# A change to a kernel

A Trainium2 kernel in raw Bass. Each change is traced through the code before it is run; then its result is given, and at the end why.

## The inputs

The reference program's inputs, by name, type and shape:

~~~text
L0_attn_x: float32 [8, 512, 128]
L0_attn_Wq: float32 [128, 128]
L0_attn_bq: float32 [128]
L0_attn_Wk: float32 [128, 128]
L0_attn_bk: float32 [128]
L0_attn_Wv: float32 [128, 128]
L0_attn_bv: float32 [128]
L0_attn_Wo: float32 [128, 128]
L0_attn_bo: float32 [128]
L0_attn_Wq_lsr: float32 [16, 8, 32]
L0_attn_Wk_lsr: float32 [16, 8, 32]
L0_ffn_ln_w: float32 [128]
L0_ffn_ln_b: float32 [128]
L0_ffn_router_w: float32 [128, 8]
L0_ffn_gate_w: float32 [8, 128, 256]
L0_ffn_up_w: float32 [8, 128, 256]
L0_ffn_down_w: float32 [8, 256, 128]
L0_ffn_sh_gate: float32 [128, 256]
L0_ffn_sh_up: float32 [128, 256]
L0_ffn_sh_down: float32 [256, 128]
L0_c: float32 [8, 128]
L0_wmod: float32 [128, 768]
L1_attn_Wk: float32 [128, 128]
L1_attn_Wv: float32 [128, 128]
L1_attn_Wr: float32 [128, 128]
L1_attn_Wo: float32 [128, 128]
L1_attn_time_decay: float32 [128]
L1_attn_time_first: float32 [128]
L1_attn_time_mix_key: float32 [128]
L1_attn_time_mix_value: float32 [128]
L1_attn_time_mix_receptance: float32 [128]
L1_ffn_Win: float32 [128, 64]
L1_ffn_bin_: float32 [64]
L1_ffn_W1: float32 [64, 16]
L1_ffn_b1: float32 [64, 16]
L1_ffn_W2: float32 [64, 16]
L1_ffn_b2: float32 [64]
L1_ffn_Wout: float32 [64, 128]
L1_ffn_bout: float32 [128]
L1_c: float32 [8, 128]
L1_wmod: float32 [128, 768]
~~~

## The kernel

This version passes the check below. Parts that the changes do not touch are left out, as marked.

~~~python
from contextlib import ExitStack
import concourse.bass as bass
from concourse import mybir
F32 = mybir.dt.float32
BF16 = mybir.dt.bfloat16
ALU = mybir.AluOpType
ACT = mybir.ActivationFunctionType
AX_X = mybir.AxisListType.X
P = 128
D = 128
B, T = 8, 512
NB = T // P
H, DH, RANK = 16, 8, 32
HG = 4
NG = H // HG
# ... lines 16 to 20 left out
M, INNER = 64, 16
HP = INNER // 2
# ... lines 23 to 30 left out
SHIFT, SCALE1, GATE = 0, 1, 2
def wait(eng, sem, value):
    if not (isinstance(value, int) and value <= 0):
        eng.wait_ge(sem, value)
def wait_apart(eng, sem, value, passed):
    if isinstance(value, int):
        wait(eng, sem, value)
    else:
        eng.wait_ge(sem, value)
        eng.sem_inc(passed, 1)
# ... lines 41 to 43 left out
def build(nc, ctx, a, out):
# ... lines 45 to 48 left out
    ps = ctx.enter_context(nc.psum_tensor("ps", [P, 8, 512], F32))
# ... lines 50 to 54 left out
    mod = [sb(f"mod{l}", [D, 6, B]) for l in range(2)]
# ... lines 56 to 58 left out
    def col(name):
        i = NAMES.index(name)
        return vec[:, i:i + 1]
# ... lines 62 to 75 left out
    Wc = sb("Wc", [P, HP, D])
    w1p = sb("w1p", [P, HP])
    b1p = sb("b1p", [P, HP])
# ... lines 79 to 92 left out
def setup(nc, a, sb0, sem, ps, xT, ident, identb, neghalf, one_col, mod, col, WqP, WkP, WvT, WoT, gab,
          gu_w, down_w, shg_w, shu_w, shd_w, router_w, Wmix, WoR, Win2, Wc, w1p, b1p):
    with ExitStack() as c:
# ... lines 96 to 116 left out
        consts_ready, turned, folded, copied = sem("consts_ready"), sem("turned"), sem("folded"), sem("copied")
# ... lines 118 to 147 left out
        with nc.Block() as block:
# ... lines 149 to 201 left out
            def _(act):
# ... lines 203 to 207 left out
                act.activation(th[:].rearrange("p l b -> p (l b)"), ps[:, 0, 256:256 + 2 * B], ACT.Tanh,
                               scale=0.5).then_inc(tanh_ready, 1)
            @block.vector
            def _(dve):
# ... lines 212 to 219 left out
                dve.tensor_tensor(col("cst"), col("bout"), ps[:, 0, 302:303], ALU.add)
# ... lines 221 to 232 left out
                for k, m in enumerate(("mk", "mv", "mr")):
                    dve.tensor_scalar(omm[:, k:k + 1], col(m), -1.0, 1.0, ALU.mult, ALU.add).then_inc(td_ready, 1)
# ... lines 235 to 245 left out
                dve.tensor_tensor(col("bo2"), col("bo"), ps[:, 3, 0:1], ALU.add).then_inc(td_ready, 1)
                dve.wait_ge(folded, 3)
                for l in range(2):
                    dve.tensor_copy(mod[l][:].rearrange("p j b -> p (j b)"), ps[:, 4 + l, 0:6 * B]).then_inc(td_ready, 1)
                dve.wait_ge(td_ready, 15)
                for l in range(2):
                    for s in range(2):
# ... lines 253 to 255 left out
                        dve.tensor_scalar(gabs[:, l, s, :], g, -1.0, None, ALU.mult).then_inc(td_ready, 1)
# ... lines 257 to 264 left out
                for l in range(2):
                    for s in range(2):
                        dve.scalar_tensor_tensor(mod[l][:, 3 * s + GATE, :], gtmp[:, l, s, :], -1.0,
                                                 gabs[:, l, s, :], ALU.add, ALU.mult).then_inc(td_ready, 1)
# ... lines 269 to 272 left out
                dve.tensor_copy(col("bqP"), ps[:, 6, P:P + 1]).then_inc(td_ready, 1)
def attention(nc, a, sb, sem, ps, xT, ident, identb, neghalf, mod, col, WqP, WkP, WvT, WoT, gab):
    x_in = [sb(f"x_in{p}", [P, NB, D]) for p in range(2)]
    xn = sb("xn", [P, NB, D])
# ... lines 277 to 285 left out
    V = [sb(f"V{p}", [P, NB, D]) for p in range(2)]
# ... lines 287 to 318 left out
    passed = sem("a_passed")
# ... lines 320 to 334 left out
    with nc.Block() as block:
        @block.sync
        def _(sp):
            def load_x(b, par):
                if not isinstance(b, int) or b >= 2:
                    wait_apart(sp, xt_filled, b - 1, passed)
                    wait_apart(sp, xn_ready, b - 1, passed)
                wait(sp, x_loaded, 16 * b)
                sp.dma_start(x_in[par][:], a["L0_attn_x"][b].rearrange("(n p) f -> p n f", p=P)).then_inc(x_loaded, 16)
            def move_qk(b, par):
                wait_apart(sp, split_done, 2 * b + 2, passed)
                if not isinstance(b, int) or b >= 2:
                    wait_apart(sp, pv_done, NG * (b - 1), passed)
                else:
                    sp.wait_ge(init_done, INIT)
                wait(sp, qk_moved, QK_DMAS * b)
                for s in range(SLOTS):
                    rows = slice(DH * s, DH * (s + 1))
                    sp.dma_start(Qs[par][rows, :, :], part[:, 0, s // NPART, :]).then_inc(qk_moved, 16)
                    sp.dma_start(Ks[par][rows, :, :], part[:, 1, s % NPART, :]).then_inc(qk_moved, 16)
                sp.dma_start(Qs[par][MAX_ROW:MAX_ROW + NPART, :, :], zero48[:]).then_inc(qk_moved, 16)
            def move_nm(b, par):
                sp.wait_ge(nm_copied, b + 1)
                sp.dma_start(Qs[par][MAX_ROW:MAX_ROW + NPART, :, :], nmT[:]).then_inc(nm_moved, 16)
# ... lines 359 to 371 left out
        def _(pool):
# ... lines 373 to 379 left out
            pool.memset(xn[:, 0, :], 0.0).then_inc(mask_done, 1)
# ... lines 381 to 384 left out
            for h in range(2):
                pool.tensor_copy(maskT[:, h, :], xn[:, 0, :]).then_inc(mask_done, 1)
            def rstd_of(b):
                wait_apart(pool, stats_chain, 2 * NB * (b + 1), passed)
                pool.tensor_scalar(rstd[:], mv[:, :, 1], EPS, None, ALU.add).then_inc(pool_chain, 1)
# ... lines 390 to 397 left out
        def _(pe):
# ... lines 399 to 467 left out
            def groups(b, par, with1, with2):
                if with2:
                    wait_apart(pe, nm_moved, 16 * (b + 1), passed)
                if with1:
                    wait_apart(pe, qk_moved, QK_DMAS * (b + 2), passed)
# ... lines 473 to 543 left out
        def _(act):
            act.sem_inc(exp_done, RING)
            act.sem_inc(y_copied, 1)
            def one(b):
                return slice(b, b + 1) if isinstance(b, int) else bass.ds(b, 1)
            def copy_x(b):
                act.wait_ge(xt_filled, b + 1)
                act.activation(xT[:, b, :], X2[1], ACT.Identity, bias=gab[:, one(b)]).then_inc(xt_copied, 1)
            def copy_h(b):
                act.wait_ge(ht_filled, b + 1)
                wait(act, v_filled, b)
                act.activation(hT[:], A[0][:, 0, :], ACT.Identity, bias=mod[:, SHIFT, one(b)],
                               scale=mod[:, SCALE1, one(b)]).then_inc(ht_ready, 1)
            def split(b):
                act.wait_ge(qk_filled, b + 1)
                wait(act, qk_moved, QK_DMAS * b)
                for k, (bank, bias) in enumerate(((A[0][:, 1, :], "bqP"), (A[1][:, 0, :], "bkP"))):
                    act.activation(full[:, k, :], bank, ACT.Identity, bias=col(bias)).then_inc(full_ready, 1)
                    act.activation(part[:, k, 0, :], bank, ACT.Identity, bias=col(bias)).then_inc(full_ready, 1)
                for k in range(2):
                    act.wait_ge(rest_ready, 2 * b + k + 1)
                    act.activation(part[:, k, 1, :], rest[:, k, :], ACT.Copy).then_inc(part1_ready, 1)
            def groups(b, par):
                with act.Fori(0, NG) as g:
                    t = NG * b + g
                    act.activation(Vg[:, :, :, 0:DH],
                                   V[par][:, :, bass.ds(g * (HG * DH), HG * DH)].rearrange("p n (h d) -> p n h d", h=HG),
                                   ACT.Copy).then_inc(vg_ready, 1)
# ... lines 572 to 582 left out
                    act.activation(yT[:, g, :], Y, ACT.Copy).then_inc(y_copied, 1)
            def copy_maxima(b):
                act.wait_ge(nm_filled, b + 1)
                wait(act, nm_moved, 16 * b)
                act.activation(nmT[:], X2[0].bitcast(BF16)[0:NPART * H, 0:T], ACT.Copy).then_inc(nm_copied, 1)
            def copy_y(b):
                act.wait_ge(ynt_filled, b + 1)
                act.activation(ynT[:], C, ACT.Copy).then_inc(ynt_ready, 1)
# ... lines 591 to 613 left out
        def _(dve):
            dve.sem_inc(max_taken, RING)
            dve.sem_inc(x_done, 1)
# ... lines 617 to 626 left out
            def norm_stats(b, par):
# ... lines 628 to 631 left out
                wait(dve, pool_chain, 2 * b)
                wait_apart(dve, xn_ready, b, passed)
                for n in range(NB):
                    dve.bn_aggr(mv[:, n, :], stats[:, n, :]).then_inc(stats_chain, 1)
            def normalize(b, par):
                dve.wait_ge(pool_chain, 2 * b + 2)
                dve.wait_ge(stats_chain, 2 * NB * (b + 1))
                wait(dve, ht_filled, b)
                for n in range(NB):
                    last = dve.tensor_scalar(xn[:, n, :], x_in[par][:, n, :], mv[:, n, 0:1], rstd[:, n:n + 1],
                                             ALU.subtract, ALU.mult)
                last.then_inc(xn_ready, 1)
            def split(b, par):
                for k in range(2):
                    dve.wait_ge(full_ready, 4 * b + 2 * k + 2)
                    wait(dve, split_done, 2 * b)
# ... lines 648 to 669 left out
            def split_maxima(b, par):
                dve.wait_ge(max_taken, NG * N1 * (b + 1) + RING)
                wait(dve, nm_filled, b)
# ... lines 673 to 679 left out
            def divide(b):
                dve.wait_ge(yt_filled, b + 1)
                turned = ps[:, 0:NG, :].rearrange("p g (n h r) -> p g n h r", n=NB, h=HG)
                wait(dve, yn_ready, NB * b)
                for g in range(NG):
                    dve.reciprocal(rec[:, g, :, :], turned[:, g, :, :, DH]).then_inc(rec_ready, 1)
                dve.wait_ge(rec_ready, NG * (b + 1))
                wait(dve, ynt_filled, b)
                for n in range(NB):
                    dve.tensor_tensor(yn[:, n, :, :].rearrange("p (g h) d -> p g h d", g=NG), turned[:, :, n, :, 0:DH],
                                      rec[:, :, n, :].unsqueeze(3).to_broadcast([P, NG, HG, DH]),
                                      ALU.mult).then_inc(yn_ready, 1)
            def add_output(b):
                dve.wait_ge(o_filled, b + 1)
                one = slice(b, b + 1) if isinstance(b, int) else bass.ds(b, 1)
                dve.scalar_tensor_tensor(xT[:, b, :], Y, mod[:, GATE, one], xT[:, b, :],
                                         ALU.mult, ALU.add).then_inc(x_done, 1)
# ... lines 697 to 719 left out
def moe(nc, sb, sem, ps, xT, ident, neghalf, mod, col, gu_w, down_w, shg_w, shu_w, shd_w, router_w,
        hall, pos_i, sorted_out):
    FIRST = 3
# ... lines 723 to 725 left out
    xc = [sb(f"xc{p}", [D, T]) for p in range(2)]
    hT = [sb(f"hTm{p}", [D, T]) for p in range(2)]
    nT = [sb(f"nTm{p}", [D, T]) for p in range(2)]
    xn = [sb(f"xnm{k}", [P, NB, D]) for k in range(2)]
# ... lines 730 to 739 left out
    before = sb("before", [P, P])
# ... lines 741 to 767 left out
    PA, PB, PC, PD = (ps[:, k, :] for k in range(4))
# ... lines 769 to 775 left out
    xc_ready, h_ready, h_kept, n_ready = sem("m_xc_ready"), sem("m_h_ready"), sem("m_h_kept"), sem("m_n_ready")
    n_kept, rows_kept, logits_filled = sem("m_n_kept"), sem("m_rows_kept"), sem("m_logits")
    tokens_filled = [sem(f"m_tokens{k}") for k in range(2)]
    turned = [sem(f"m_turned{k}") for k in range(2)]
# ... lines 780 to 788 left out
    t_turned, t_hT, t_down, t_out = (sem(f"m_t_{k}") for k in ("turned", "hT", "down", "out"))
    passed = sem("m_passed")
    CONSTS = 11
    TOP_READY, HERE_READY, ROWS_READY, EXPERTS_READY = 1, 5, 19, 22
    def one(b):
        return slice(b, b + 1) if isinstance(b, int) else bass.ds(b, 1)
    def blocks(b):
        return slice(NB * b, NB * (b + 1)) if isinstance(b, int) else bass.ds(NB * b, NB)
    def late(b, n):
        return not isinstance(b, int) or b >= n
# ... lines 799 to 822 left out
    with nc.Block() as block:
        @block.sync
        def _(sp):
            sp.wait_ge(zero_ready, 1)
# ... lines 827 to 829 left out
            def store(t, k):
                half = (k // 2) % 2
                wait_apart(sp, t_out, t + 2, passed)
                if isinstance(t, int):
                    dst = sorted_out[t * P:(t + 2) * P, :]
                else:
                    dst = sorted_out[bass.ds(t * P, 2 * P), :]
                sp.dma_start(dst.rearrange("(n p) f -> p n f", p=P), tout[half][:]).then_inc(t_stored[half], 16)
            def step(t, k):
                if late(t, GROUP):
                    wait_apart(sp, t_hid, t - GROUP + 1, passed)
                src = sorted_in[t * P:(t + 1) * P, :] if isinstance(t, int) else sorted_in[bass.ds(t * P, P), :]
                sp.dma_start(tin[k][:], src).then_inc(t_loaded[k], 16)
                if k % 2 and late(t, GROUP + 1):
                    store(t - GROUP - 1, k - 1)
            sp.wait_ge(scattered, 16 * BLOCKS)
# ... lines 846 to 852 left out
            for half in range(2):
                sp.wait_ge(t_stored[half], 16 * (TILES // 4))
        @block.gpsimd
        def _(pool):
# ... lines 857 to 864 left out
            def rstd_of(k, b):
                pool.wait_ge(stats_chain[k], 2 * NB * (b + 1))
                if late(b, 1):
                    wait_apart(pool, xn_ready[k], b, passed)
                pool.tensor_scalar(rstd[k][:], mv[k][:, :, 1], EPS, None, ALU.add).then_inc(rstd_chain[k], 1)
                pool.wait_ge(rstd_chain[k], 2 * b + 1)
                pool.tensor_tensor(rstd[k][:], rstd[k][:], neghalf[:], ALU.pow).then_inc(rstd_chain[k], 1)
            def step(s, par, do_first, do_second):
                if do_first:
                    rstd_of(0, s + 1)
                if do_second:
                    rstd_of(1, s)
                    wait_apart(pool, xn_ready[1], s + 1, passed)
                    pool.tensor_copy(rows[:, blocks(s), 0:D], xn[1][:]).then_inc(rows_kept, 1)
                    wait_apart(pool, n_ready, s + 1, passed)
                    pool.tensor_copy(nall[:, s, :], nT[par][:]).then_inc(n_kept, 1)
# ... lines 881 to 900 left out
        def _(pe):
            cols = lambda n: slice(n * P, (n + 1) * P)
            def turn(bank, src, signal):
                for n in range(NB):
                    last = pe.transpose(bank[:, cols(n)], src(n), ident[:])
                last.then_inc(signal, 1)
            def step(s, par, do_first, do_second):
                new = 1 - par
                if do_first:
                    pe.wait_ge(xc_ready, s + 2)
                    wait(pe, xn_ready[0], s + 1)
                    turn(PA, lambda n: xc[new][:, cols(n)], tokens_filled[0])
                if do_second:
                    pe.wait_ge(h_ready, s + 1)
                    wait(pe, xn_ready[1], s)
                    turn(PC, lambda n: hT[par][:, cols(n)], tokens_filled[1])
                if do_first:
                    pe.wait_ge(xn_ready[0], s + 2)
                    wait(pe, h_ready, s + 1)
                    turn(PB, lambda n: xn[0][:, n, :], turned[0])
                if do_second:
                    pe.wait_ge(xn_ready[1], s + 1)
                    wait(pe, n_ready, s)
                    turn(PD, lambda n: xn[1][:, n, :], turned[1])
                    pe.wait_ge(n_ready, s + 1)
                    for n in range(NB):
                        last = pe.matmul(LOG[:, one(NB * s + n), :].rearrange("p o e -> p (o e)"),
                                         nT[par][:, cols(n)], router_w[:], start=True, stop=True,
                                         skip_group_check=True)
                    last.then_inc(logits_filled, 1)
# ... lines 931 to 938 left out
            def shared(b, par, do_up, do_down):
                for c in range(HC):
                    if do_up:
                        if late(b, 1):
                            pe.wait_ge(hid_ready, HC * (b - 1) + c + 1)
                        pe.matmul(G[c], shg_w[:, cols(c)], nall[:, b, :], start=True, stop=True)
                        pe.matmul(U[c], shu_w[:, cols(c)], nall[:, b, :], start=True, stop=True).then_inc(gu_filled, 1)
                if do_down:
                    if late(b, 2):
# ... lines 948 to 953 left out
            def turn_in(t, k):
# ... lines 955 to 957 left out
                if late(t, 2):
                    pe.wait_ge(t_n, t - 1)
                pe.transpose(TIN[two], tin[k][:, 0:D], ident[:]).then_inc(t_in, 1)
            def up(t, k, e):
                pe.wait_ge(t_n, t + 1)
                if late(t, 2):
                    pe.wait_ge(t_hid, t - 1)
                w = gu_w[:, one(e), :].rearrange("p o f -> p (o f)")
                pe.matmul(TGU[k % 2], tn[k % 2][:], w, start=True, stop=True).then_inc(t_gu, 1)
            def turn_hidden(t, k):
                two = k % 2
                pe.wait_ge(t_hid, t + 1)
                if late(t, 2):
                    pe.wait_ge(t_hT, t - 1)
                for c in range(HC):
                    last = pe.transpose(THT[two][:, cols(c)], thid[two][:, cols(c)], ident[:])
                last.then_inc(t_turned, 1)
            def down(t, k, e):
                two = k % 2
                pe.wait_ge(t_hT, t + 1)
                if late(t, 2):
                    pe.wait_ge(t_out, t - 1)
                for c in range(HC):
                    w = down_w[:, one(e), c, :].rearrange("p o f -> p (o f)")
# ... lines 982 to 1015 left out
        def _(act):
            def copy_x(b, par):
                if late(b, 2):
                    act.wait_ge(tokens_filled[0], b - 1)
                act.activation(xc[par][:], xT[:, b, :], ACT.Copy).then_inc(xc_ready, 1)
            def step(s, par, do_first, do_second):
                new = 1 - par
                if do_first:
                    if late(s, 1):
                        act.wait_ge(tokens_filled[1], s)
                    act.wait_ge(turned[0], s + 2)
                    if late(s, 1):
                        act.wait_ge(h_kept, s)
                    act.activation(hT[new][:], PB, ACT.Identity, bias=mod[:, FIRST + SHIFT, one(s + 1)],
                                   scale=mod[:, FIRST + SCALE1, one(s + 1)]).then_inc(h_ready, 1)
                if do_second:
                    if late(s, 2):
                        act.wait_ge(logits_filled, s - 1)
                        act.wait_ge(n_kept, s - 1)
                    act.wait_ge(turned[1], s + 1)
                    act.activation(nT[par][:], PD, ACT.Identity, bias=col("ln_b"), scale=col("ln_w")).then_inc(n_ready, 1)
                if do_first:
                    act.wait_ge(h_ready, s + 2)
                    act.activation(hall[:, s + 1, :], hT[new][:], ACT.Copy).then_inc(h_kept, 1)
                    if not isinstance(s, int) or 0 <= s < B - 2:
                        copy_x(s + 2, par)
# ... lines 1042 to 1045 left out
            act.activation(th_top[:], top[:], ACT.Tanh, scale=0.5).then_inc(th_ready, 1)
            def shared(b, par, do_up, do_down):
                for c in range(HC if do_up else 0):
                    act.wait_ge(gu_filled, HC * b + c + 1)
                    if late(b, 1):
                        act.wait_ge(silu_ready, HC * (b - 1) + c + 1)
                    act.activation(th[c][:], G[c], ACT.Tanh, scale=0.5).then_inc(tanh_ready, 1)
            shared_steps(act, shared)
            def n_of(t, k):
                two = k % 2
                act.wait_ge(t_in, t + 1)
                if late(t, 2):
                    act.wait_ge(t_gu, t - 1)
                act.activation(tn[two][:], TIN[two], ACT.Identity, bias=col("ln_b"), scale=col("ln_w")).then_inc(t_n, 1)
            def tanh_of(t, k):
                two = k % 2
                act.wait_ge(t_gu, t + 1)
                if late(t, 2):
                    act.wait_ge(t_sil, t - 1)
                act.activation(tth[two][:], TGU[two][:, 0:HID], ACT.Tanh, scale=tin[k][:, D:D + 1]).then_inc(t_th, 1)
            def hidden_of(t, k):
                two = k % 2
                act.wait_ge(t_turned, t + 1)
                if late(t, 2):
                    act.wait_ge(t_down, t - 1)
                act.activation(thT[two][:].rearrange("p c n -> p (c n)"), THT[two], ACT.Copy).then_inc(t_hT, 1)
# ... lines 1072 to 1082 left out
        def _(dve):
# ... lines 1084 to 1088 left out
            def norm_stats(k, b):
                dve.wait_ge(tokens_filled[k], b + 1)
                bank = (PA, PC)[k]
# ... lines 1092 to 1094 left out
                wait(dve, rstd_chain[k], 2 * b)
                wait_apart(dve, xn_ready[k], b, passed)
                for m in range(NB):
                    dve.bn_aggr(mv[k][:, m, :], stats[k][:, m, :]).then_inc(stats_chain[k], 1)
            def normalize(k, b):
                bank = (PA, PC)[k]
                dve.wait_ge(rstd_chain[k], 2 * b + 2)
                dve.wait_ge(stats_chain[k], 2 * NB * (b + 1))
                wait(dve, turned[k], b)
                if k == 1:
                    wait(dve, rows_kept, b)
                for m in range(NB):
                    last = dve.tensor_scalar(xn[k][:, m, :], bank[:, m * P:(m + 1) * P], mv[k][:, m, 0:1],
                                             rstd[k][:, m:m + 1], ALU.subtract, ALU.mult)
                last.then_inc(xn_ready[k], 1)
            def step(s, par, do_first, do_second):
                if do_first:
                    norm_stats(0, s + 1)
                if do_second:
                    norm_stats(1, s)
                if do_first:
                    normalize(0, s + 1)
                if do_second:
                    normalize(1, s)
# ... lines 1119 to 1126 left out
            link(dve.tensor_tensor(key[:], key[:], prio[:], ALU.mult))
# ... lines 1128 to 1131 left out
            link(dve.tensor_scalar(rows[:, :, D], th_top[:], 0.25, 0.25, ALU.mult, ALU.add))
            link(dve.scalar_tensor_tensor(rows[:, :, D + 1], rows[:, :, D], 2.0, rows[:, :, D], ALU.mult, ALU.mult))
# ... lines 1134 to 1136 left out
            link(dve.tensor_tensor_scan(sums[:, 1:], totals[:].rearrange("p e n -> p (e n)"), none[:], 0.0,
                                        ALU.add, ALU.add))
# ... lines 1139 to 1142 left out
            link(dve.tensor_reduce(etiles[:], over[:], AX_X, ALU.add))
            link(dve.tensor_tensor_scan(first[:, 1:], etiles[:], none[:, 0:E], 0.0, ALU.add, ALU.add))
            link(dve.scalar_tensor_tensor(shift[:], first[:, 0:E], float(P), starts[:, :, 0], ALU.mult, ALU.subtract))
            dve.wait_ge(counted, 2)
            link(dve.tensor_tensor(place[:], RANKS.rearrange("p (n e) -> p n e", e=E),
                                   starts.rearrange("p e n -> p n e"), ALU.add))
            link(dve.tensor_tensor(place[:], place[:], shift[:].unsqueeze(1).to_broadcast([P, BLOCKS, E]), ALU.add))
            link(dve.tensor_tensor(place[:], place[:], here[:], ALU.mult))
            link(dve.tensor_reduce(pos[:], place[:], AX_X, ALU.add))
# ... lines 1152 to 1154 left out
            link(dve.tensor_reduce(expert[:], later[:], AX_X, ALU.add))
            link(dve.tensor_copy(expert_i[:], expert[:]))
            def shared(b, par, do_up, do_down):
                for c in range(HC if do_up else 0):
                    dve.wait_ge(tanh_ready, HC * b + c + 1)
                    dve.scalar_tensor_tensor(sil[c][:], th[c][:], 1.0, G[c], ALU.add, ALU.mult).then_inc(silu_ready, 1)
                    dve.wait_ge(silu_ready, HC * b + c + 1)
                    if late(b, 2):
                        dve.wait_ge(down_done, b - 1)
                    dve.scalar_tensor_tensor(hid[par][:, c, :], sil[c][:], 0.5, U[c], ALU.mult,
                                             ALU.mult).then_inc(hid_ready, 1)
                if do_down:
                    dve.wait_ge(down_done, b)
                    dve.tensor_tensor(hall[:, b - 1, :], hall[:, b - 1, :], OUT, ALU.add).then_inc(shared_added, 1)
            dve.wait_ge(h_kept, B)
            shared_steps(dve, shared)
            def hidden(t, k):
                two = k % 2
                dve.wait_ge(t_th, t + 1)
                dve.scalar_tensor_tensor(tsil[two][:], tth[two][:], 1.0, TGU[two][:, 0:HID], ALU.add,
                                         ALU.mult).then_inc(t_sil, 1)
                dve.wait_ge(t_sil, t + 1)
                if late(t, 2):
                    dve.wait_ge(t_turned, t - 1)
                dve.scalar_tensor_tensor(thid[two][:], tsil[two][:], tin[k][:, D + 1:D + 2], TGU[two][:, HID:],
                                         ALU.mult, ALU.mult).then_inc(t_hid, 1)
            def output(t, k, i):
                half, two = (k // 2) % 2, k % 2
                dve.wait_ge(t_down, t + 1)
                if two == 0 and late(t, 4):
                    dve.wait_ge(t_stored[half], 16 * (GROUP // 4 * i + k // 4))
                dve.tensor_copy(tout[half][:, two, :], TY[two]).then_inc(t_out, 1)
            def tile(t, k, i):
                if not (isinstance(t, int) and t + 1 >= TILES):
                    hidden(t + 1, (k + 1) % GROUP)
                if late(t, 1):
# ... lines 1191 to 1194 left out
def mixing(nc, out, sb, sem, ps, xT, ident, neghalf, mod0, mod, col, Wmix, WoR, Win2, Wc, w1p, b1p, hall, pos_i,
           sorted_out):
    GATE0 = 3 + GATE
    back = [sb(f"back{p}", [P, NB, D]) for p in range(2)]
    total = sb("total", [D, T])
    xc = [sb(f"xc_t{p}", [D, T]) for p in range(2)]
    hp = sb("hp", [D, T + 1])
    xm = [sb(f"xm{p}", [D, T]) for p in range(2)]
    xn = [sb(f"xnt{k}", [P, NB, D]) for k in range(2)]
# ... lines 1204 to 1220 left out
    h2 = sb("h2", [D, T])
    units = sb("s_mlp", [P, T])
    RR = 4
    r = [sb(f"relu{k}", [P, T]) for k in range(RR)]
    mlp = sb("mlp", [D, T])
    xo = sb("xo", [D, T])
    y_out = [sb(f"y_out{p}", [P, NB, D]) for p in range(2)]
    PA, PB, K, V, R, S, O, O2 = (ps[:, k, :] for k in range(8))
    NORM_IN = (PA, O)
    init_done, init_dve = sem("t_init"), sem("t_init_dve")
    fetched = [sem(f"t_fetched{p}") for p in range(2)]
    back_turned, total_ready, xc_ready = sem("t_back_turned"), sem("t_total"), sem("t_xc")
    tokens_filled = [sem(f"t_tokens{k}") for k in range(2)]
    turned = [sem(f"t_turned{k}") for k in range(2)]
    stats_chain = [sem(f"t_stats{k}") for k in range(2)]
    rstd_chain = [sem(f"t_rstd{k}") for k in range(2)]
    xn_ready = [sem(f"t_xn{k}") for k in range(2)]
    h_ready = [sem(f"t_h{k}") for k in range(2)]
    kvr_filled, th_ready, scan_chain, ex_ready = sem("t_kvr"), sem("t_thr"), sem("t_chain"), sem("t_ex")
    pool_done, y_ready, o_filled, xm_ready = sem("t_pool"), sem("t_y"), sem("t_o"), sem("t_xm")
    s_filled, s_ready, relu_ready, relu_used = sem("t_s_filled"), sem("t_s"), sem("t_relu"), sem("t_relu_used")
    mlp_chain, xo_turned, yo_ready, stored = sem("t_mlp"), sem("t_xo_turned"), sem("t_yo"), sem("t_stored")
    passed = sem("t_passed")
    MX, ARG1, MO, ARG3, DEN, E2V, NUM, N2, DENOM, REC, NUMER, RY = range(1, 13)
# ... lines 1245 to 1250 stand in the diff
    def one(b):
        return slice(b, b + 1) if isinstance(b, int) else bass.ds(b, 1)
# ... lines 1253 to 1276 stand in the diff
                if b >= 2:
                    pool.wait_ge(back_turned, b - 1)
                for n in range(NB):
                    pool.indirect_dma_start(back[b % 2][:, n, :], None, sorted_out,
                                            bass.IndirectOffsetOnAxis(pos_i[:, NB * b + n:NB * b + n + 1], 0)
                                            ).then_inc(fetched[b % 2], 16)
            fetch(0)
            pool.memset(hp[:, 0:1], 0.0).then_inc(init_done, 1)
            pool.memset(mx[:, 0:1], TINY_MX).then_inc(init_done, 1)
            pool.memset(num[:, 0:1], 0.0).then_inc(init_done, 1)
            pool.memset(den[:, 0:1], 0.0).then_inc(init_done, 1)
            def rstd_of(k, b):
                pool.wait_ge(stats_chain[k], 2 * NB * (b + 1))
                wait(pool, xn_ready[k], b)
                pool.tensor_scalar(rstd[k][:], mv[k][:, :, 1], EPS, None, ALU.add).then_inc(rstd_chain[k], 1)
                pool.tensor_scalar(nmean[k][:], mv[k][:, :, 0], -1.0, None, ALU.mult).then_inc(rstd_chain[k], 1)
                pool.wait_ge(rstd_chain[k], RSTEPS * b + 1)
                pool.tensor_tensor(rstd[k][:], rstd[k][:], neghalf[:], ALU.pow).then_inc(rstd_chain[k], 1)
# ... lines 1295 to 1307 stand in the diff
                    pool.wait_ge(scan_chain, CH * s + DEN)
                    pool.tensor_tensor(d1[:], ex[:, 2, :], den[:, before], ALU.mult).then_inc(pool_done, 1)
                    pool.wait_ge(scan_chain, CH * s + NUM)
                    pool.tensor_tensor(n1[:], ex[:, 2, :], num[:, before], ALU.mult).then_inc(pool_done, 1)
                if front:
                    rstd_of(0, s + 1)
                if s + 2 < B:
                    fetch(s + 2)
        @block.tensor
        def _(pe):
            def cols(n):
                return slice(n * P, (n + 1) * P)
            def turn(bank, src, signal):
# ... lines 1321 to 1351 stand in the diff
                    turn(PB, lambda n: xn[0][:, n, :], turned[0])
                    pe.wait_ge(h_ready[0], s + 2)
                    if mix:
                        pe.wait_ge(scan_chain, CH * s + N2)
                        pe.wait_ge(th_ready, s + 1)
# ... lines 1357 to 1373 stand in the diff
        def _(act):
            def normalize(k, b):
                act.wait_ge(rstd_chain[k], RSTEPS * (b + 1))
                wait(act, turned[k], b)
                for n in range(NB):
# ... lines 1379 to 1391 stand in the diff
                    act.wait_ge(pool_done, PCH * s + ARG0)
                    act.activation(ex[:, 0, :], arg[:, 0, :], ACT.Exp, bias=col("ntd")).then_inc(ex_ready, 1)
# ... lines 1394 to 1430 stand in the diff
            dve.memset(mo[:], 1.0).then_inc(init_dve, 1)
            dve.wait_ge(init_dve, 1)
            dve.tensor_scalar(tdB[:], mo[:], col("ntd"), None, ALU.mult).then_inc(init_dve, 1)
            dve.wait_ge(init_dve, 2)
            dve.wait_ge(init_done, 4)
            def norm_stats(k, b):
                dve.wait_ge(tokens_filled[k], b + 1)
                for n in range(NB):
                    dve.bn_stats(stats[k][:, n, :], NORM_IN[k][:, n * P:(n + 1) * P]).then_inc(stats_chain[k], 1)
                dve.wait_ge(stats_chain[k], 2 * NB * b + NB)
# ... lines 1441 to 1447 stand in the diff
                    dve.wait_ge(scan_chain, CH * s + n)
                if mix:
                    dve.wait_ge(kvr_filled, 3 * s + 3)
                    wait(dve, pool_done, PCH * s)
                    link(dve.tensor_tensor_scan(mx[:, now], tdB[:], K, TINY_MX, ALU.add, ALU.max))
                    after(MX)
                    wait(dve, ex_ready, EXPS * s)
                    link(dve.tensor_tensor(arg[:, 1, :], K, mx[:, now], ALU.subtract))
# ... lines 1456 to 1462 stand in the diff
                    if late(s, 1):
                        dve.wait_ge(tokens_filled[0], s)
                    dve.tensor_tensor(total[:], hall[:, s + 1, :], PA, ALU.add).then_inc(total_ready, 1)
                    dve.wait_ge(total_ready, s + 2)
                    dve.scalar_tensor_tensor(xc[1 - par][:], total[:], mod0[:, GATE0, one(s + 1)], xT[:, s + 1, :],
                                             ALU.mult, ALU.add).then_inc(xc_ready, 1)
                if mix:
                    dve.wait_ge(ex_ready, EXPS * s + 2)
                    link(dve.tensor_tensor_scan(den[:, now], ex[:, 0, :], ex[:, 1, :], 0.0, ALU.mult, ALU.add))
                    link(dve.tensor_tensor(e2v[:], ex[:, 1, :], V, ALU.mult))
                    after(E2V)
                    link(dve.tensor_tensor_scan(num[:, now], ex[:, 0, :], e2v[:], 0.0, ALU.mult, ALU.add))
                    dve.wait_ge(ex_ready, EXPS * s + 3)
# ... lines 1476 to 1481 stand in the diff
                    after(DENOM)
                    link(dve.reciprocal(recd[:], denom[:]))
                    dve.wait_ge(pool_done, PCH * s + N1)
                    link(dve.tensor_tensor(numer[:], n1[:], n2[:], ALU.add))
                    after(NUMER)
                    dve.wait_ge(th_ready, s + 1)
                    link(dve.scalar_tensor_tensor(ry[:], thr[:], 1.0, numer[:], ALU.add, ALU.mult))
# ... lines 1489 to 1503 stand in the diff
_INS = ["L0_attn_x", "L0_attn_Wq", "L0_attn_bq", "L0_attn_Wk", "L0_attn_bk", "L0_attn_Wv", "L0_attn_bv",
        "L0_attn_Wo", "L0_attn_bo", "L0_attn_Wq_lsr", "L0_attn_Wk_lsr", "L0_ffn_ln_w", "L0_ffn_ln_b",
        "L0_ffn_router_w", "L0_ffn_gate_w", "L0_ffn_up_w", "L0_ffn_down_w", "L0_ffn_sh_gate",
        "L0_ffn_sh_up", "L0_ffn_sh_down", "L0_c", "L0_wmod", "L1_attn_Wk", "L1_attn_Wv", "L1_attn_Wr",
        "L1_attn_Wo", "L1_attn_time_decay", "L1_attn_time_first", "L1_attn_time_mix_key",
        "L1_attn_time_mix_value", "L1_attn_time_mix_receptance", "L1_ffn_Win", "L1_ffn_bin_", "L1_ffn_W1",
        "L1_ffn_b1", "L1_ffn_W2", "L1_ffn_b2", "L1_ffn_Wout", "L1_ffn_bout", "L1_c", "L1_wmod"]
def kernel(**inputs):
# ... lines 1512 to 1525 left out
~~~

## The check

Each version is built for the chip and then run in the instruction-level simulator with its race detector on. The run must end, and the outputs must be finite and agree with the reference within bounds. A version can fail by a data race, a semaphore race, a deadlock, NaN or inf, wrong values, a read of memory that it has not written, or a refusal by the build. The simulator fills memory that was never written with NaN and refuses most reads of bytes that still belong to an earlier tile.

## Change 1, to the kernel above

~~~diff
--- before.py
+++ after.py
@@ -1245,6 +1245,7 @@
     CH = RY
     ARG0, ARG2, D1, N1 = range(1, 5)
     PCH = N1
+    YO0, XO0, STORED0, USED0 = 1, 1, 32, 4
     RSTEPS = 4
     EXPS = 3
     before, now = slice(0, T), slice(1, T + 1)
@@ -1253,24 +1254,26 @@
     def late(b, n):
         return not isinstance(b, int) or b >= n
     def steps(eng, step):
-        step(-1, 1, True, False, False)
-        step(0, 0, True, True, False)
-        step(1, 1, True, True, True)
+        step(-1, 1, True, False, False, False)
+        step(0, 0, True, True, False, False)
+        step(1, 1, True, True, True, False)
         with eng.Fori(1, B // 2 - 1) as i:
             for q in range(2):
-                step(2 * i + q, q, True, True, True)
-        step(B - 2, 0, True, True, True)
-        step(B - 1, 1, False, True, True)
-        step(B, 0, False, False, True)
+                step(2 * i + q, q, True, True, True, True)
+        step(B - 2, 0, True, True, True, True)
+        step(B - 1, 1, False, True, True, True)
+        step(B, 0, False, False, True, True)
+        step(B + 1, 1, False, False, False, True)
     with nc.Block() as block:
         @block.sync
         def _(sp):
+            sp.sem_inc(stored, STORED0)
             def store(b, par):
-                wait_apart(sp, stored, 16 * b, passed)
-                sp.wait_ge(yo_ready, b + 1)
+                wait_apart(sp, stored, 16 * b + STORED0, passed)
+                wait_apart(sp, yo_ready, b + 1 + YO0, passed)
                 sp.dma_start(out[b].rearrange("(n p) f -> p n f", p=P), y_out[par][:]).then_inc(stored, 16)
-            steps(sp, lambda s, par, front, mix, with_mlp: store(s - 1, 1 - par) if with_mlp else None)
-            sp.wait_ge(stored, 16 * B)
+            steps(sp, lambda s, par, front, mix, mid, end: store(s - 2, par) if end else None)
+            sp.wait_ge(stored, 16 * B + STORED0)
         @block.gpsimd
         def _(pool):
             def fetch(b):
@@ -1295,13 +1298,13 @@
                 pool.wait_ge(rstd_chain[k], RSTEPS * b + 3)
                 pool.tensor_tensor(nmean[k][:], nmean[k][:], rstd[k][:], ALU.mult).then_inc(rstd_chain[k], 1)
             for s in range(-1, B + 1):
-                front, mix, with_mlp = s + 1 < B, 0 <= s < B, s >= 1
+                front, mix, mid = s + 1 < B, 0 <= s < B, s >= 1
                 if mix:
                     pool.wait_ge(scan_chain, CH * s + MX)
                     pool.tensor_tensor(arg[:, 0, :], mx[:, before], mx[:, now], ALU.subtract).then_inc(pool_done, 1)
                     pool.wait_ge(scan_chain, CH * s + MO)
                     pool.tensor_tensor(arg[:, 2, :], mx[:, before], mo[:], ALU.subtract).then_inc(pool_done, 1)
-                if with_mlp:
+                if mid:
                     rstd_of(1, s - 1)
                 if mix:
                     pool.wait_ge(ex_ready, EXPS * s + 3)
@@ -1321,31 +1324,36 @@
                 for n in range(NB):
                     last = pe.transpose(bank[:, cols(n)], src(n), ident[:])
                 last.then_inc(signal, 1)
-            def step(s, par, front, mix, with_mlp, i=None):
-                old = 1 - par
-                def add_units(p):
-                    pe.wait_ge(relu_ready, HP * (s - 1) + p + 1)
-                    pe.matmul(O2, Wc[:, p, :], r[p % RR][:], start=(p == 0), stop=(p == HP - 1)).then_inc(relu_used, 1)
+            def step(s, par, front, mix, mid, end):
+                other = 1 - par
+                def add_units(pairs):
+                    for p in pairs:
+                        pe.wait_ge(relu_ready, HP * (s - 2) + p + 1)
+                        pe.matmul(O2, Wc[:, p, :], r[p % RR][:], start=(p == 0), stop=(p == HP - 1)).then_inc(relu_used, 1)
                 if front:
-                    pe.wait_ge(fetched[old], 8 * NB * (s + 1 + (2 - old)))
+                    pe.wait_ge(fetched[other], 8 * NB * (s + 1 + (2 - other)))
                     wait(pe, xn_ready[0], s + 1)
-                    turn(PA, lambda n: back[old][:, n, :], back_turned)
-                if with_mlp:
+                    turn(PA, lambda n: back[other][:, n, :], back_turned)
+                if mid:
                     pe.wait_ge(xm_ready, s)
-                    turn(O, lambda n: xm[old][:, cols(n)], tokens_filled[1])
+                    turn(O, lambda n: xm[other][:, cols(n)], tokens_filled[1])
+                if end:
+                    pe.wait_ge(yo_ready, s - 2 + YO0)
+                    add_units(range(0, 3))
                 if front:
                     pe.wait_ge(xc_ready, s + 2)
-                    turn(PA, lambda n: xc[old][:, cols(n)], tokens_filled[0])
-                if with_mlp:
+                    turn(PA, lambda n: xc[other][:, cols(n)], tokens_filled[0])
+                if end:
+                    add_units(range(3, 5))
+                if mid:
                     pe.wait_ge(xn_ready[1], s)
-                    wait(pe, mlp_chain, 2 * (s - 1))
-                    turn(O2, lambda n: xn[1][:, n, :], turned[1])
-                if with_mlp:
+                    wait(pe, s_ready, s - 1)
+                    turn(S, lambda n: xn[1][:, n, :], turned[1])
+                if end:
+                    add_units(range(5, HP))
+                if mid:
                     pe.wait_ge(h_ready[1], s)
-                    wait(pe, yo_ready, s - 1)
                     pe.matmul(S, Win2[:].rearrange("p q m -> p (q m)"), h2[:], start=True, stop=True).then_inc(s_filled, 1)
-                    for p in range(RR):
-                        add_units(p)
                 if front:
                     pe.wait_ge(xn_ready[0], s + 2)
                     wait(pe, h_ready[0], s + 1)
@@ -1357,17 +1365,15 @@
                     for k, bank in enumerate((K, V, R)):
                         pe.matmul(bank, Wmix[:, 2 * k, :], hp[:, 1:T + 1], start=True, stop=False)
                         pe.matmul(bank, Wmix[:, 2 * k + 1, :], hp[:, 0:T], start=False, stop=True).then_inc(kvr_filled, 1)
-                if with_mlp:
-                    for p in range(RR, HP):
-                        add_units(p)
+                if end:
+                    pe.wait_ge(mlp_chain, 2 * (s - 1))
+                    turn(O2, lambda n: xo[:, cols(n)], xo_turned)
                 if mix:
                     pe.wait_ge(y_ready, s + 1)
                     wait(pe, xn_ready[1], s)
                     pe.matmul(O, WoR[:], y[:], start=True, stop=True).then_inc(o_filled, 1)
-                if with_mlp:
-                    pe.wait_ge(mlp_chain, 2 * s)
-                    pe.wait_ge(s_ready, s)
-                    turn(S, lambda n: xo[:, cols(n)], xo_turned)
+            pe.sem_inc(xo_turned, XO0)
+            pe.sem_inc(relu_used, USED0)
             pe.wait_ge(init_done, 4)
             steps(pe, step)
         @block.scalar
@@ -1379,13 +1385,15 @@
                     last = act.activation(xn[k][:, n, :], NORM_IN[k][:, n * P:(n + 1) * P], ACT.Identity,
                                           bias=nmean[k][:, n:n + 1], scale=rstd[k][:, n:n + 1])
                 last.then_inc(xn_ready[k], 1)
-            def step(s, par, front, mix, with_mlp):
-                def relu(p):
-                    n = HP * (s - 1) + p
-                    if late(s, 2) or p >= RR:
-                        act.wait_ge(relu_used, n - RR + 1)
-                    act.activation(r[p % RR][:], units[:], ACT.Relu, bias=b1p[:, p:p + 1],
-                                   scale=w1p[:, p:p + 1]).then_inc(relu_ready, 1)
+            def step(s, par, front, mix, mid, end):
+                def relu(pairs):
+                    for p in pairs:
+                        act.wait_ge(relu_used, HP * (s - 2) + p - RR + 1 + USED0)
+                        act.activation(r[p % RR][:], units[:], ACT.Relu, bias=b1p[:, p:p + 1],
+                                       scale=w1p[:, p:p + 1]).then_inc(relu_ready, 1)
+                if end:
+                    act.wait_ge(s_ready, s - 1)
+                    relu(range(0, 2))
                 if mix:
                     act.wait_ge(scan_chain, CH * s + ARG1)
                     act.activation(ex[:, 1, :], arg[:, 1, :], ACT.Exp).then_inc(ex_ready, 1)
@@ -1394,37 +1402,41 @@
                     act.wait_ge(pool_done, PCH * s + ARG2)
                     act.wait_ge(scan_chain, CH * s + ARG3)
                     act.activation(ex[:, 2:4, :], arg[:, 2:4, :], ACT.Exp).then_inc(ex_ready, 1)
-                if with_mlp:
+                if end:
+                    relu(range(2, 4))
+                if mid:
                     normalize(1, s - 1)
+                if end:
+                    relu(range(4, 5))
+                if mid:
                     act.wait_ge(turned[1], s)
                     wait(act, s_filled, s - 1)
-                    act.activation(h2[:], O2, ACT.Identity, bias=mod[:, 3 + SHIFT, one(s - 1)],
+                    act.activation(h2[:], S, ACT.Identity, bias=mod[:, 3 + SHIFT, one(s - 1)],
                                    scale=mod[:, 3 + SCALE1, one(s - 1)]).then_inc(h_ready[1], 1)
+                if end:
+                    relu(range(5, 6))
+                if front:
+                    normalize(0, s + 1)
                 if mix:
-                    act.wait_ge(scan_chain, CH * s + ARG3)
+                    act.wait_ge(kvr_filled, 3 * s + 3)
                     act.activation(thr[:], R, ACT.Tanh, scale=0.5).then_inc(th_ready, 1)
-                if with_mlp:
+                if end:
+                    relu(range(6, HP))
+                if front:
+                    act.wait_ge(turned[0], s + 2)
+                    wait(act, kvr_filled, 3 * (s + 1))
+                    act.activation(hp[:, 1:T + 1], PB, ACT.Identity, bias=mod[:, SHIFT, one(s + 1)],
+                                   scale=mod[:, SCALE1, one(s + 1)]).then_inc(h_ready[0], 1)
+                if mid:
                     act.wait_ge(s_filled, s)
                     if late(s, 2):
                         act.wait_ge(relu_ready, HP * (s - 1))
                     act.activation(units[:], S, ACT.Identity, bias=col("bin")).then_inc(s_ready, 1)
-                    act.wait_ge(s_ready, s)
-                    for p in range(RR):
-                        relu(p)
-                if front:
-                    normalize(0, s + 1)
-                    act.wait_ge(turned[0], s + 2)
-                    wait(act, kvr_filled, 3 * (s + 1))
-                    act.activation(hp[:, 1:T + 1], PB, ACT.Identity, bias=mod[:, SHIFT, one(s + 1)],
-                                   scale=mod[:, SCALE1, one(s + 1)]).then_inc(h_ready[0], 1)
-                if with_mlp:
-                    for p in range(RR, HP):
-                        relu(p)
-                if with_mlp:
-                    act.wait_ge(xo_turned, s)
-                    if late(s, 3):
-                        act.wait_ge(stored, 16 * (s - 2))
-                    act.activation(y_out[1 - par][:].rearrange("p n f -> p (n f)"), S, ACT.Copy).then_inc(yo_ready, 1)
+                if end:
+                    act.wait_ge(xo_turned, s - 1 + XO0)
+                    act.wait_ge(stored, 16 * (s - 3) + STORED0)
+                    act.activation(y_out[par][:].rearrange("p n f -> p (n f)"), O2, ACT.Copy).then_inc(yo_ready, 1)
+            act.sem_inc(yo_ready, YO0)
             steps(act, step)
         @block.vector
         def _(dve):
@@ -1441,7 +1453,7 @@
                 wait_apart(dve, rstd_chain[k], RSTEPS * b, passed)
                 for n in range(NB):
                     dve.bn_aggr(mv[k][:, n, :], stats[k][:, n, :]).then_inc(stats_chain[k], 1)
-            def step(s, par, front, mix, with_mlp):
+            def step(s, par, front, mix, mid, end):
                 def link(ins):
                     ins.then_inc(scan_chain, 1)
                 def after(n):
@@ -1456,7 +1468,7 @@
                     link(dve.scalar_tensor_tensor(mo[:], K, col("tf"), mx[:, before], ALU.add, ALU.max))
                     after(MO)
                     link(dve.scalar_tensor_tensor(arg[:, 3, :], K, col("tf"), mo[:], ALU.add, ALU.subtract))
-                if with_mlp:
+                if mid:
                     norm_stats(1, s - 1)
                 if front:
                     dve.wait_ge(back_turned, s + 2)
@@ -1476,6 +1488,13 @@
                     link(dve.tensor_tensor(n2[:], ex[:, 3, :], V, ALU.mult))
                 if front:
                     norm_stats(0, s + 1)
+                if end:
+                    dve.wait_ge(relu_used, HP * (s - 1) + USED0)
+                    dve.tensor_scalar(mlp[:], O2, col("cst"), mod[:, 3 + GATE, one(s - 2)], ALU.add,
+                                      ALU.mult).then_inc(mlp_chain, 1)
+                    dve.wait_ge(mlp_chain, 2 * (s - 2) + 1)
+                    dve.wait_ge(xo_turned, s - 2 + XO0)
+                    dve.tensor_tensor(xo[:], mlp[:], xm[par][:], ALU.add).then_inc(mlp_chain, 1)
                 if mix:
                     dve.wait_ge(pool_done, PCH * s + D1)
                     link(dve.tensor_tensor(denom[:], d1[:], ex[:, 3, :], ALU.add))
@@ -1489,15 +1508,10 @@
                     after(RY)
                     wait(dve, o_filled, s)
                     dve.scalar_tensor_tensor(y[:], ry[:], 0.5, recd[:], ALU.mult, ALU.mult).then_inc(y_ready, 1)
-                if with_mlp:
-                    dve.wait_ge(relu_used, HP * s)
-                    dve.tensor_scalar(mlp[:], O2, col("cst"), mod[:, 3 + GATE, one(s - 1)], ALU.add,
-                                      ALU.mult).then_inc(mlp_chain, 1)
-                    dve.wait_ge(mlp_chain, 2 * (s - 1) + 1)
-                    wait(dve, xo_turned, s - 1)
-                    dve.tensor_tensor(xo[:], mlp[:], xm[1 - par][:], ALU.add).then_inc(mlp_chain, 1)
                 if mix:
                     dve.wait_ge(o_filled, s + 1)
+                    if late(s, 2):
+                        dve.wait_ge(mlp_chain, 2 * (s - 1))
                     dve.scalar_tensor_tensor(xm[par][:], O, mod[:, GATE, one(s)], xc[par][:], ALU.mult,
                                              ALU.add).then_inc(xm_ready, 1)
             steps(dve, step)
~~~

### Trace

1. Hunks in order.
- Constants `YO0, XO0, STORED0, USED0 = 1, 1, 32, 4`.
- `steps` gets a fourth flag and a step `B + 1`. SP raises `stored` by 32 and stores block `s - 2` from `y_out[par]`.
- Pool renames a flag.
- PE: units go to block s-2 in three pieces in bank O2. The xn[1] turn moves from O2 to S, the xo turn from S to O2. `xo_turned` and `relu_used` get starting values.
- ACT: relus are spread over the step, h2 reads S, y_out reads O2, `thr` waits on `kvr_filled`, and `yo_ready` gets a starting value.
- DVE: mlp/xo move before denom, for block s-2, and xm gains a wait on `mlp_chain`.

2. Trips. B=8: s=-1, 0, 1 are unrolled, i=1,2 give s=2..5, then come 6, 7, 8, 9. The end stage runs at s=2..9, blocks 0..7. Mid runs at s=1..8, blocks 0..7. Parity: s=2 has par 0 and block 0; s=9 has par 1 and block 7. Pool's loop stops at s=8, where `rstd_of(1, 7)` is the last one needed. All argument lists carry six values.

3. `stored`. SP adds 32, then store b waits for 16b+32, so stores are serial. ACT at s waits for 16(s-3)+32: 16 at s=2, 32 at s=3 (both met by the start value), 48 at s=4, which only store 0 can supply. y_out[0] at s=4 was last read by store 0. At s=9 the wait is 128, stores 0..5 complete, and y_out[1] was last read by store 5. The last wait is 160 = 32+128. The Trainium skill (DMA page) advises a dedicated semaphore that is 0 at first DMA use, and this one is 32. The increment comes from the issuing engine before any of its DMAs, and every value stays a multiple of 16, so no partial DMA count can satisfy a wait meant for an earlier store. The arithmetic holds; the departure from that advice stays a small risk.

4. `yo_ready`. ACT adds 1 at the start, then 1 per copy. SP waits b+2, the value after copy b. PE waits s-1: 1 at s=2 (start value), 2 at s=3 (copy 0), 8 at s=9 (copies 0..6). Copy s-3 must have read O2 before unit 0 overwrites it, and that is this wait.

5. O2 over one step. PE accumulates eight units; DVE waits `HP * (s - 1) + USED0`: 12 at s=2, i.e. 4+8, and 68 at s=9, i.e. 4+64. Matmuls complete in program order, so all eight have landed. mlp reads O2; xo raises `mlp_chain` to 2(s-1); PE waits for that value before turning xo into O2. ACT waits `xo_turned` ≥ s: at s=2 that is 1+1. It then reads O2, and step 4 guards the next write. TensorE, VectorE and ScalarE never meet in this bank unsynchronised. Other turns between the pieces go to PA and S, so no `first_mm` clear hits O2 between p=0 and p=7.

6. xo and mlp. The xo write waits `xo_turned` ≥ s-1: 1 at s=2, 2 at s=3, which is the turn of block 0. mlp is rewritten at s+1 only after units that waited for `yo_ready`, which followed the xo turn and so the previous xo. Closed.

7. S. turn(S) waits `s_ready` ≥ s-1, so the previous units copy has read S. ACT reads S into h2 after `turned[1]`; the Win2 matmul waits `h_ready[1]` ≥ s, so that read is over; units waits `s_filled`. h2 is rewritten only after `s_filled` ≥ s-1. DVE no longer meets S. Dropping the old `yo_ready` wait here is right, since y_out now leaves from O2.

8. units and r. relu at s reads units of block s-2, written at s-1; `act.wait_ge(s_ready, s - 1)` gives 1 at s=2 and 8 at s=9. units is overwritten at s after `relu_ready` ≥ 8(s-1): 8 at s=2, the eight relus just issued. Slot wait is 8(s-2)+p+1: at s=2, p=0..3 gives 1..4, met by USED0; p=4 gives 5, after unit 0. At s=3, p=0 gives 9 = 4+5, unit 4 of block 0, which used slot 0. Closed.

9. xm. The block s-2 copy sits in xm[s%2]=xm[par]. xo reads it in step s, and the xm write of step s comes later with `mlp_chain` ≥ 2(s-1), exactly after that xo. For s<2 no old reader exists. The write-then-read order on DVE comes through `xm_ready`, PE's turn, and `tokens_filled[1]`, waited on in `norm_stats` at s-1. PE's read of xm is closed by the same token.

10. Is `thr` still protected once its wait is `kvr_filled`? R is filled when 3s+3 arrives. The old thr is read by RY of s-1, a scan_chain link; ACT passed `CH * s + ARG1` and `ARG3` earlier in this same step, which includes every link of s-1. Closed. R is rewritten only after `th_ready`.

11. Can the new order form a cycle? Middle trip s=4.
- PE: turn back, turn O, units 0-2. These need relus 0..2; relu 2 follows the three exps, which need MX, ARG1, MO, ARG3 and Pool's two subtractions. DVE does these before `norm_stats(1)`, so they do not wait on the units.
- PE then turns xc. DVE's xc needs only `back_turned`, already issued. Units 3-4: relu 3 precedes normalize(1); relu 4 follows normalize(1), whose stats come from turn O, and needs unit 0.
- turn(S) needs xn_ready[1]; ACT makes h2, then relu 5, needing unit 1. Unit 5 can run.
- relus 6, 7 follow normalize(0, 5) and thr. normalize(0) needs `norm_stats(0)`, which DVE issues before its new `relu_used` wait, and Pool's `rstd_of(0)`, which needs DEN and NUM, also earlier on DVE. thr needs a K/V/R fill made at s=3.
- PE finishes units, matmul S, turn PB; ACT makes hp with `kvr_filled` 15 from s=3; N2 is already issued on DVE. Then DVE mlp/xo, PE turn O2, ACT y copy.
- DVE's tail gives y, PE fills O, DVE writes xm. Nothing waits backward.

12. Edges. s=1 has no end stage: units waits s_filled 1, after PE's matmul S, which needs only h2. s=7 has no front; PE skips PB and K/V/R, and the hp write is skipped too. s=8 has mid and end: `relu_ready` ≥ 56 equals seven end stages. s=9 has end alone: `mlp_chain` 16 = two per block for eight blocks. No wait is left short.

13. xc and PA. normalize(0) moved earlier on ACT but keeps its `rstd_chain` wait; PE's next turn into PA keeps `xn_ready[0]`. xc[1-par] is written after `tokens_filled[1]` ≥ s, which follows `xm_ready` s, so its last reader is done. y's reuse keeps `o_filled` s.

14. Starting increments are issued ahead of the same engine's later increments: PE before its first matmul, ACT before its first activation of the block. No wait can be met early by a stray increment. New operands are legal: ACT reads PSUM to SBUF, DVE takes one PSUM input, transposes write PSUM.

15. Weighing. No fault was found. The riskiest new access is unit 0 of the next block writing O2 while ACT may still copy y out; `pe.wait_ge(yo_ready, s - 2 + YO0)` closes it. The residual risk is a DMA semaphore that starts at 32. The forecast is that the version passes.

Verdict before the run: it passes the check (chance of passing: 85 in 100).

### Result

The version passed the check.

## Why change 1 passed

A near version deadlocked:

~~~text
DeadlockException: Deadlock detected!
simulate(): machine quiescent with 11 timeline(s) still parked — deadlock:
  Core 0: PE waits for ACT, ACT waits for PE.
  The program has branches, so an instruction said to be still to come may never run.
  Core 0: PE is stuck at I-6424 (Matmult, kernel.py:1332): t_relu (Sem227) is 6 and must be >= 7. ACT I-6787 (Activation, kernel.py:1392) adds 1 on each pass of its loop, and ACT is stuck in that loop at I-6868; 47 more instructions would add to it.
[cut]
~~~

From that version to this one:

~~~diff
--- before.py
+++ after.py
@@ -1421,4 +1421,6 @@
                     act.wait_ge(kvr_filled, 3 * s + 3)
                     act.activation(thr[:], R, ACT.Tanh, scale=0.5).then_inc(th_ready, 1)
+                if end:
+                    relu(range(6, HP))
                 if front:
                     act.wait_ge(turned[0], s + 2)
@@ -1426,6 +1428,4 @@
                     act.activation(hp[:, 1:T + 1], PB, ACT.Identity, bias=mod[:, SHIFT, one(s + 1)],
                                    scale=mod[:, SCALE1, one(s + 1)]).then_inc(h_ready[0], 1)
-                if end:
-                    relu(range(6, HP))
                 if mid:
                     act.wait_ge(s_filled, s)
~~~

The relus are now spread through ACT's step, while PE takes them in the middle of its own step, so a misplaced relu could close a cycle.

PE runs `add_units(range(5, HP))` before `turn(PB, lambda n: xn[0][:, n, :], turned[0])`. ACT waits for that turn in `act.wait_ge(turned[0], s + 2)`, before it writes `hp`. The passing version issues `relu(range(6, HP))` ahead of that wait. Relus 6 and 7 then need only units 2 and 3, which PE issued earlier, and `normalize(0, s + 1)` and `thr` before them need nothing later than PE's stalled units.

The near version put the same relus after `hp`. At s=2, unit 6 waits for 8·0+6+1 = 7, and the message gives exactly that: `t_relu` is 6 and must be >= 7. ACT had issued relus 0 to 5 and was parked at I-6868. The printed part of the message does not name that instruction's semaphore; likely it is the `turned[0]` wait, since "PE waits for ACT, ACT waits for PE".

The rule comes from the code and the message: ACT runs its instructions, and PE its matmuls, in program order, so a wait must not stand ahead of the work that lets the other engine reach its signal. The other reuse waits, for O2, S, xo and xm, count out.

The trace in hindsight. The forecast was right. Step 11 decided it: relus 6 and 7 follow `normalize(0, 5)` and `thr`, and PE turns PB only after its units. It did not single out the position ahead of `hp` as the fragile point; step 15 named O2 reuse instead.

Step 3 is false in "every value stays a multiple of 16": on HWDGE the semaphore jumps to 16 − k, then climbs by 1. The waits are multiples of 16 and the stores are serial, so its conclusion stands. Step 7 says that DVE "no longer meets S", but in the printed code DVE did not touch S before the change either. Step 11 says that DVE's xc "needs only `back_turned`"; the code also has `dve.wait_ge(tokens_filled[0], s)`, which the step before has already met, so the order argument stands.

The pass settles the starting value 32 on `stored` for the simulator only; the chip was not run, and the Trainium skill's DMA page asks for 0 at first DMA use.

To carry over. When work in one engine's step is spread between its other tasks, check for each moved piece that no wait ahead of it needs a signal that the other engine issues only after consuming that piece.
